# A change to a kernel

A Trainium2 kernel in raw Bass. Each change is traced through the code before it is run; then its result is given, and at the end why.

## The inputs

From the reference program:

~~~python
kernel_name = 'mk_gnn_resnorm_d4_gnn_r8_d2a9d0'
~~~

The reference program's inputs, by name, type and shape:

~~~text
x: float32 [512, 512]
src: int32 [16384]
dst: int32 [16384]
edge_weight: float32 [16384]
L0_gnn_Wqkv: float32 [1536, 512]
L0_gnn_bqkv: float32 [1536]
L0_gnn_Wo: float32 [512, 512]
L0_gnn_bo: float32 [512]
L0_gnn_W1: float32 [512, 512]
L0_gnn_b1: float32 [512]
L0_gnn_g1: float32 [512]
L0_gnn_beta1: float32 [512]
L0_gnn_g2: float32 [512]
L0_gnn_beta2: float32 [512]
L1_gnn_wc: float32 [512, 512]
L1_gnn_wn: float32 [512, 512]
L1_gnn_bias: float32 [512]
L2_gnn_Wq: float32 [512, 512]
L2_gnn_bq: float32 [512]
L2_gnn_Wk: float32 [512, 512]
L2_gnn_bk: float32 [512]
L2_gnn_Wv: float32 [512, 512]
L2_gnn_bv: float32 [512]
L2_gnn_Wo: float32 [512, 512]
L2_gnn_bo: float32 [512]
L2_gnn_W1: float32 [512, 1024]
L2_gnn_b1: float32 [1024]
L2_gnn_W2: float32 [1024, 512]
L2_gnn_b2: float32 [512]
L2_gnn_g1: float32 [512]
L2_gnn_be1: float32 [512]
L2_gnn_g2: float32 [512]
L2_gnn_be2: float32 [512]
L3_gnn_W: float32 [512, 1024]
L3_gnn_b: float32 [512]
~~~

## The kernel

This version passes the check below. Parts that the changes do not touch are left out, as marked.

~~~python
import concourse.bass as bass
from concourse import mybir
from contextlib import ExitStack
FP32 = mybir.dt.float32
BF16 = mybir.dt.bfloat16
FP16 = mybir.dt.float16
I32 = mybir.dt.int32
ALU = mybir.AluOpType
ACT = mybir.ActivationFunctionType
AX = mybir.AxisListType
P = 128
N = 512
D = 512
NB = N // P
H = 8
HD = D // H
E_ = 16384
NT = E_ // P
NG = NT // 2
WIN = 32
NWIN = N // WIN
GI = 4
NI = NG // GI
NEG = -1000000000.0
EPS = 1e-05
SCALE = HD ** -0.5
R = 4
NU = 2 * NB
UN = N // 2
UNIT_HEADS = [0, 2, 4, 6, 1, 3, 5, 7]
def ring_order():
    order = []
    def add(stage, index, engine):
        order.append(((stage,) + tuple(index), engine))
# ... lines 35 to 98 left out
ORDER = ring_order()
POS = {name: k for k, (name, _) in enumerate(ORDER)}
EMPTIED = {}
# ... lines 102 to 105 left out
def gnn_program(nc, a, out):
    ctx = ExitStack()
    with ctx:
        def sb(name, shape, dt=FP32):
            return ctx.enter_context(nc.sbuf_tensor(name, shape, dt))
        def sem(name):
            return ctx.enter_context(nc.semaphore(name))
        key_dram = nc.dram_tensor("key_scratch", [NT, P], FP32, kind="Internal").ap()
        X = sb("X", [P, NB, D])
        HH = sb("HH", [P, NB, D])
        RB = sb("RB", [P, NB, D])
        QB = sb("QB", [P, NB, N])
        KB = sb("KB", [P, NB, N])
        VB = sb("VB", [P, NB, D])
        WA = sb("WA", [P, 4, NB, D])
        XT = WA[:, 3, :, :]
        rhs = WA[:, :, :, :].rearrange("p w b n -> p (w b n)").bitcast(BF16).rearrange("p (t k n) -> p t k n", t=NT, k=4)
        WB = sb("WB", [P, NB, D])
        WC = sb("WC", [P, NB, D])
        A_SD = sb("A_SD", [P, NB, N])
        W_SD = sb("W_SD", [P, NB, N])
        G = sb("G", [P, E_])
        probs = G[:, :].rearrange("p (k n) -> p k n", n=N)
        wqkv2 = G[:, 0:6144].rearrange("p (w k n) -> p w k n", w=3, k=NB)
        wcn = G[:, 8192:12288].rearrange("p (w k n) -> p w k n", w=2, k=NB)
        w22 = G[:, 12288:16384].rearrange("p (k n) -> p k n", k=2 * NB)
        sT = G[:, 0:8192].rearrange("p (s h n) -> p s h n", s=4, h=H)
        max_tree = G[:, 8192:9216].rearrange("p (h n) -> p h n", h=4)
        sum_tree = G[:, 9216:11264].rearrange("p (s h n) -> p s h n", s=2, h=4)
        share = G[:, 11264:11520]
        FT = G[:, 0:4096].rearrange("p (f n) -> p f n", f=2 * NB)
        A_DS = WA[:, 0, :, :]
        B_DS = WA[:, 1, :, :]
        probsT = [XT, WA[:, 2, :, :]]
        vec = sb("vec", [P, 9, D])
        col = sb("col", [P, 6, NB])
        q0s = sb("q0s", [P, 2, NB])
        ident = sb("ident", [P, P])
        ones_row = sb("ones_row", [1, P])
        eps = sb("eps", [P, 1])
        st = sb("st", [P, 2, 8])
        mv = sb("mv", [P, 2, 2])
        sd = sb("sd", [P, 2, 1])
# ... lines 149 to 154 left out
        rc = sb("rc", [P, 2, NB])
        base_row = sb("base_row", [1, NG + 8])
        base_i = sb("base_i", [1, NG], I32)
        packed_i = sb("packed_i", [1, NI], I32)
        window_i = sb("window_i", [1, NWIN], I32)
        wide_i = sb("wide_i", [1, 1], I32)
        row = sb("row", [1, 4 * P])
        hf = HH[:, :, :].rearrange("p b n -> p (b n)")
        src_i = hf[:, 0:128].bitcast(I32)
        dst_i = hf[:, 128:256].bitcast(I32)
        nat = hf[:, 256:768].rearrange("p (k e) -> p k e", k=4)
        tr = sb("tr", [P, 4, NT + 2 * GI])
        minus_src = sb("minus_src", [P, NT + 2 * GI])
        srcT, dstT, ewT, keyT = (tr[:, k, :] for k in range(4))
        later_mask = hf[:, 768:1024]
        later = hf[:, 1024:1152]
        w_rest = hf[:, 1152:1280]
        dstrel = hf[:, 1280:1280 + NT]
        parts = hf[:, 1408:1408 + 3 * NT // 2].bitcast(BF16).rearrange("p (t k) -> p t k", k=3)
        iota_w = hf[:, 1620:1636].bitcast(FP16)
        mm = hf[:, 1636:1638]
        base_bc = hf[:, 1638:1638 + NG]
        one = sb("one", [P, 1])
        rf = RB[:, :, :].rearrange("p b n -> p (b n)")
        junk = rf[:, 0:1024].bitcast(BF16).rearrange("p (s e) -> p s e", s=2 * GI)
        distance = rf[:, 1024:1024 + (GI - 1) * N // 2].bitcast(FP16).rearrange("p (q n) -> p q n", q=GI - 1)
        oh = X[:, :, :].rearrange("p b n -> p (b n)").bitcast(BF16).rearrange("p (g t n) -> p g t n", g=4, t=2)
        iota_n = sb("iota_n", [P, N], FP16)
        cnt_g = sb("cnt_g", [P, GI, NB, WIN])
        bank = [ctx.enter_context(nc.psum_tensor(f"bank{i}", [P, 512], FP32)) for i in range(8)]
        ring = bank[4:8]
        group_bank = [bank[i][:, 0:NB * 2 * WIN].rearrange("p (b k n) -> p b k n", b=NB, k=2) for i in range(GI)]
        loads = {}
        def load_sem(name):
            loads[name] = sem("ld_" + name)
            return loads[name]
        ring_full = sem("ring_full")
        act_emptied = sem("act_emptied")
        dve_emptied = sem("dve_emptied")
        key_ready = sem("key_ready")
        key_stored = sem("key_stored")
        edges_float = sem("edges_float")
        tile_ranges = sem("tile_ranges")
        edges_turned = sem("edges_turned")
        ranges_turned = sem("ranges_turned")
        base_ready = sem("base_ready")
        base_spread = sem("base_spread")
        consts = sem("consts")
        zeroed = sem("zeroed")
        diag_set = sem("diag_set")
        compared = sem("compared")
        flags_done = sem("flags_done")
        dst_relative = sem("dst_relative")
        src_turned = sem("src_turned")
        windows_ready = sem("windows_ready")
        rhs_ready = sem("rhs_ready")
        onehot_act = sem("onehot_act")
        distance_ready = sem("distance_ready")
        rebuild_step = sem("rebuild_step")
        group_full = sem("group_full")
        count_ready = sem("count_ready")
        bias_cleared = sem("bias_cleared")
        group_folded = sem("group_folded")
        group_added = sem("group_added")
        bias_built = sem("bias_built")
        count_built = sem("count_built")
        dve_step = sem("dve_step")
        act_step = sem("act_step")
# ... lines 223 to 228 left out
        stats_ready = sem("stats_ready")
        std_ready = sem("std_ready")
        h_ready = sem("h_ready")
        x_ready = sem("x_ready")
        resid_ready = sem("resid_ready")
        degree_ready = sem("degree_ready")
        centered = sem("centered")
        soft_exp = sem("soft_exp")
        soft_sum = sem("soft_sum")
        soft_ready = sem("soft_ready")
        notadj_ready = sem("notadj_ready")
        out_stored = sem("out_stored")
        NADJ = sb("NADJ", [P, 2, UN])
        block = ctx.enter_context(nc.Block())
        def wait_emptied(eng, name):
            engine, count = EMPTIED[name]
            eng.wait_ge(act_emptied if engine == "A" else dve_emptied, count)
        def wait_full(eng, name):
            eng.wait_ge(ring_full, POS[name] + 1)
        def bank_of(name):
            return ring[POS[name] % R]
        def blocks(w):
            return w.rearrange("(k p) n -> p k n", p=P)
        all_loads = ["src", "dst", "ew", "xT", "wq0", "wk0", "wv0", "x", "wo0", "w10", "wcn", "bias1", "b3",
                     "col", "wqkv2", "wo2", "w12a", "w12b", "w22", "w3a", "w3b"] + VECTORS_0 + VECTORS_2 + \
# ... lines 254 to 259 left out
        def _(sp):
            def load(name, dst, src):
                sp.dma_start(dst, src).then_inc(loads[name], 16)
            def load_vector(name):
                load(name, vec[:, slot[name], :], a[name].partition_broadcast(P))
# ... lines 265 to 267 left out
            load("xT", XT[:, :, :], blocks(a["xT"]))
            load("wq0", WA[:, 0, :, :], blocks(a["wqkv0"][:, 0:D]))
            load("col", col[:, :, :], a["cols"].rearrange("p (g k) -> p g k", k=NB))
            sp.wait_ge(key_ready, 1)
            sp.dma_start(key_dram, nat[:, 3, :]).then_inc(key_stored, 16)
            load("wk0", WA[:, 1, :, :], blocks(a["wqkv0"][:, D:2 * D]))
            sp.wait_ge(key_stored, 16)
            flat = key_dram.rearrange("t e -> (t e)")
            for c in range(4):
                load(f"key{c}", G[:, c * 4096:(c + 1) * 4096], flat[c * 4096:(c + 1) * 4096].partition_broadcast(P))
                if c == 0:
                    load("wv0", WA[:, 2, :, :], blocks(a["wqkv0"][:, 2 * D:3 * D]))
                    load("bv0", vec[:, slot["bv0"], :], a["bqkv0"][2 * D:3 * D].partition_broadcast(P))
            load("wo0", WB[:, :, :], blocks(a["wo0"]))
# ... lines 282 to 294 left out
            load("wo2", WB[:, :, :], blocks(a["wo2"]))
            load("w3a", WA[:, 1, :, :], blocks(a["w3"][0:D, :]))
            load("w3b", WA[:, 2, :, :], blocks(a["w3"][D:2 * D, :]))
            load("w22", w22, a["w22"].rearrange("(k p) n -> p k n", p=P))
            wait_full(sp, ("W1", NB - 1))
# ... lines 300 to 303 left out
            for b in range(NB):
                sp.wait_ge(h_ready, 2 * NB + b + 1)
                sp.dma_start(out[b * P:(b + 1) * P, :], HH[:, b, :]).then_inc(out_stored, 16)
            sp.wait_ge(out_stored, 16 * NB)
        def tiles_of(c):
            return slice(0, NT) if c is None else slice(c * NT // 4, (c + 1) * NT // 4)
        def windows(eng, c, done=windows_ready):
            n = tiles_of(c).stop - tiles_of(c).start
            eng.tensor_tensor(rhs[:, tiles_of(c), 0, :],
                              iota_w.rearrange("p (k n) -> p k n", k=1).broadcast_to([P, n, WIN]),
                              dstrel[:, tiles_of(c)].rearrange("p (t k) -> p t k", k=1).broadcast_to([P, n, WIN]),
                              ALU.is_equal).then_inc(done, 1)
        def weights(eng, c, done=rhs_ready):
            t = tiles_of(c)
            n = t.stop - t.start
            if c is not None:
                eng.wait_ge(windows_ready, c + 1)
                eng.wait_ge(flags_done, c + 1)
            eng.tensor_tensor(rhs[:, t, 1:4, :], rhs[:, t, 0:1, :].broadcast_to([P, n, 3, WIN]),
                              parts[:, t, :].rearrange("p t (k n) -> p t k n", n=1).broadcast_to([P, n, 3, WIN]),
                              ALU.mult).then_inc(done, 1)
        @block.gpsimd
        def _(pool):
            steps = [0]
            def link(ins):
                steps[0] += 1
                ins.then_inc(pool_step, 1)
                pool.wait_ge(pool_step, steps[0])
            link(pool.memset(ident[:, :], 0.0))
            pool.affine_select(out=ident[:, :], in_=ident[:, :], compare_op=ALU.not_equal, fill=1.0, base=0,
                               pattern=[[-1, P]], channel_multiplier=1).then_inc(consts, 1)
            pool.memset(ones_row[:, :], 1.0).then_inc(consts, 1)
            pool.memset(eps[:, :], EPS).then_inc(consts, 1)
            pool.memset(one[:, :], 1.0).then_inc(consts, 1)
            pool.iota(iota_n[:, :], pattern=[[1, N]], base=0, channel_multiplier=0,
                      allow_small_or_imprecise_dtypes=True).then_inc(consts, 1)
            pool.iota(iota_w, pattern=[[1, WIN]], base=0, channel_multiplier=0,
                      allow_small_or_imprecise_dtypes=True).then_inc(consts, 1)
            link(pool.memset(later_mask, 1.0))
            pool.affine_select(out=later_mask, in_=later_mask, compare_op=ALU.is_gt, fill=0.0, base=0,
                               pattern=[[1, 2 * P]], channel_multiplier=-1).then_inc(consts, 1)
            pool.memset(A_SD[:, :, :], 0.0).then_inc(zeroed, 1)
            link(pool.memset(W_SD[:, :, :], NEG))
            for b in range(NB):
                pool.affine_select(out=W_SD[:, b, :], in_=W_SD[:, b, :], compare_op=ALU.not_equal, fill=0.0,
                                   base=b * P, pattern=[[-1, N]], channel_multiplier=1).then_inc(diag_set, 1)
            pool.iota(window_i[:, :], pattern=[[WIN, NWIN]], base=0, channel_multiplier=0).then_inc(zeroed, 1)
            pool.wait_ge(consts, 7)
            pool.wait_ge(src_turned, 1)
            for c in range(3):
                weights(pool, c)
            def add_counts(g, q, base):
                pool.wait_ge(count_ready, g + 1)
                pool.wait_ge(group_added, g + GI)
                win = A_SD[:, :, bass.ds(base, WIN)]
                pool.tensor_tensor(win, win, cnt_g[:, q, :, :], ALU.add).then_inc(group_added, 1)
            pool.wait_ge(base_ready, 1)
            pool.wait_ge(zeroed, 2)
            pool.engine_nop().then_inc(group_added, GI)
            wide = pool.value_load(wide_i[0:1, 0:1], min_val=0, max_val=1)
            with pool.If(wide < 1):
                with pool.Fori(0, NI) as i:
                    for q in range(GI):
                        base = pool.value_load(base_i[0:1, bass.ds(i * GI + q, 1)], min_val=0, max_val=N - WIN)
                        add_counts(i * GI + q, q, base)
            with pool.Else():
                with pool.Fori(0, NWIN) as w:
                    with pool.Fori(0, NI) as i:
                        for q in range(GI):
                            base = pool.value_load(window_i[0:1, bass.ds(w, 1)], min_val=0, max_val=N - WIN)
                            add_counts(w * NG + i * GI + q, q, base)
            pool.engine_nop().then_inc(count_built, 1)
            def resid(out_, x_, vector):
                pool.tensor_tensor(out_, x_, vec[:, slot[vector], :], ALU.add).then_inc(resid_ready, 1)
            pool.wait_ge(bias_built, 1)
            pool.wait_ge(loads["x"], 16)
            pool.wait_ge(loads["bo0"], 16)
            pool.wait_ge(loads["be20"], 16)
            for b in range(NB):
                resid(RB[:, b, :], X[:, b, :], "bo0")
            for b in range(NB):
                resid(QB[:, b, :], X[:, b, :], "be20")
            pool.wait_ge(loads["b10"], 16)
# ... lines 387 to 417 left out
        def _(act):
# ... lines 419 to 421 left out
            act.wait_ge(act_step, 2)
            def evac(name, dst, bias=None, scale=1.0, func=ACT.Identity, src=None):
                wait_full(act, name)
                src = bank_of(name)[:, :] if src is None else src(bank_of(name))
                if bias is None:
                    ins = act.activation(dst, src, ACT.Copy, scale=scale)
                else:
                    ins = act.activation(dst, src, func, bias=bias, scale=scale)
                ins.then_inc(act_emptied, 1)
            def turned(name, dst, b):
                evac(name, dst[:, :, b * P:(b + 1) * P], src=lambda t: t[:, :].rearrange("p (k n) -> p k n", k=NB))
            n_std = [0]
            def std():
                act.wait_ge(stats_ready, n_std[0] + 1)
                k = n_std[0] % 2
                act.activation(sd[:, k, :], mv[:, k, 1:2], ACT.Sqrt, bias=eps[:, :]).then_inc(std_ready, 1)
                n_std[0] += 1
# ... lines 439 to 442 left out
            def groups(q):
                return 2 if q == GI - 2 else 1
            def src_distance(t, q):
                act.activation(distance[:, q, :], iota_n[:, :], ACT.Abs, bias=minus_src[:, bass.ds(t, 1)]).then_inc(
                    distance_ready, groups(q))
            def src_onehot(count, q):
                act.wait_ge(distance_ready, count)
                act.activation(oh[:, q, 1, :], distance[:, q, :], ACT.Relu, bias=one[:, :],
                               scale=-1.0).then_inc(onehot_act, groups(q))
# ... lines 452 to 458 left out
            for h in range(H):
                for b in range(NB):
                    k = h * NB + b
                    if k % 8 == 0:
                        act.wait_ge(compared, 2 * GI + (k // 8 + 1) * (NT // 4))
                    evac(("S", h, b), probs[:, k, :])
            def take_counts(g, t_next, q):
                act.wait_ge(group_full, g + 1)
                act.wait_ge(group_added, g + 1)
                act.activation(cnt_g[:, q, :, :], group_bank[q][:, :, 0, :], ACT.Copy).then_inc(count_ready, 1)
                if q < GI - 1:
                    src_distance(t_next, q)
                    src_onehot(g + (GI + 1), q)
# ... lines 472 to 486 left out
            def exp0(h, b):
                k = h * NB + b
                act.wait_ge(row_max, k + 1)
                act.activation(probs[:, k, :], probs[:, k, :], ACT.Exp, bias=nmax[:, k:k + 1], scale=-1.0,
                               accum_out=psum_of[:, k:k + 1]).then_inc(exp_done, 1)
# ... lines 492 to 521 left out
            def exp2(u):
                act.wait_ge(centered, u + 1)
                act.activation(sT[:, u % 4, :, :], sT[:, u % 4, :, :], ACT.Exp).then_inc(soft_exp, 1)
# ... lines 525 to 551 left out
        def _(dve):
            steps = [0]
            def link(ins):
                steps[0] += 1
                ins.then_inc(dve_step, 1)
                dve.wait_ge(dve_step, steps[0])
# ... lines 558 to 567 left out
            link(dve.tensor_copy(row[:, 0:2 * P], bank[3][0:1, 0:2 * P]))
            link(dve.tensor_tensor(row[:, 2 * P:2 * P + NG], row[:, 0:P:2], row[:, 1:P:2], ALU.min))
            link(dve.tensor_tensor(row[:, 3 * P:3 * P + NG], row[:, P:2 * P:2], row[:, P + 1:2 * P:2], ALU.max))
            link(dve.tensor_scalar(base_row[:, 0:NG], row[:, 2 * P:2 * P + NG], float(N - WIN), None, ALU.min))
            link(dve.tensor_copy(base_i[:, :], base_row[:, 0:NG]))
            link(dve.tensor_scalar(base_i[:, :], base_i[:, :], 2, None, ALU.logical_shift_right))
            quarter = base_i[:, :].rearrange("p (i q) -> p i q", q=GI)
            link(dve.tensor_copy(packed_i[:, :], quarter[:, :, GI - 1]))
            for q in reversed(range(GI - 1)):
                link(dve.tensor_scalar(packed_i[:, :], packed_i[:, :], 7, None, ALU.logical_shift_left))
                link(dve.tensor_tensor(packed_i[:, :], packed_i[:, :], quarter[:, :, q], ALU.bitwise_or))
            link(dve.tensor_scalar(base_i[:, :], base_i[:, :], 2, None, ALU.logical_shift_left))
            link(dve.tensor_copy(base_row[:, 0:NG], base_i[:, :]))
            link(dve.tensor_tensor(row[:, 3 * P:3 * P + NG], row[:, 3 * P:3 * P + NG], base_row[:, 0:NG],
                                   ALU.subtract))
            link(dve.tensor_reduce(base_row[:, NG:NG + 1], row[:, 3 * P:3 * P + NG], AX.X, ALU.max))
            dve.tensor_scalar(wide_i[:, :], base_row[:, NG:NG + 1], float(WIN - 1), None,
                              ALU.is_gt).then_inc(base_ready, 1)
            dve.wait_ge(edges_turned, 1)
            link(dve.tensor_copy(tr[:, :, 0:NT], bank[2][:, :].rearrange("p (k t) -> p k t", k=4)))
            link(dve.tensor_copy(srcT[:, NT:NT + 2 * GI], srcT[:, 0:2 * GI]))
            dve.tensor_scalar(minus_src[:, :], srcT, -1.0, None, ALU.mult).then_inc(src_turned, 1)
            dve.engine_nop().then_inc(src_turned, 1)
            link(dve.tensor_copy(parts[:, 0:NT, 0], ewT[:, 0:NT]))
            link(dve.tensor_tensor(w_rest, ewT[:, 0:NT], parts[:, 0:NT, 0], ALU.subtract))
            link(dve.tensor_copy(parts[:, 0:NT, 1], w_rest))
            link(dve.tensor_tensor(w_rest, w_rest, parts[:, 0:NT, 1], ALU.subtract))
            link(dve.tensor_copy(parts[:, 0:NT, 2], w_rest))
            dve.wait_ge(base_spread, 1)
            link(dve.tensor_copy(base_bc, bank[3][:, 2 * P:2 * P + NG]))
            dve.tensor_tensor(dstrel.rearrange("p (g j) -> p g j", j=2),
                              dstT[:, 0:NT].rearrange("p (g j) -> p g j", j=2),
                              base_bc.rearrange("p (g j) -> p g j", j=1).broadcast_to([P, NG, 2]),
                              ALU.subtract).then_inc(dst_relative, 1)
            dve.wait_ge(consts, 7)
            dve.engine_nop().then_inc(compared, 2 * GI)
            for c in range(4):
                dve.wait_ge(loads[f"key{c}"], 16)
                with dve.Fori(0, NI // 4) as i:
                    t0 = i * (2 * GI) + c * (NT // 4)
                    dve.wait_ge(compared, t0 + 2 * GI)
                    for j in range(2 * GI):
                        width = P * (2 - j % 2)
                        dve.scalar_tensor_tensor(
                            out=junk[:, j, 0:width], in0=G[:, bass.ds((t0 + j) * P, width)],
                            scalar=keyT[:, bass.ds(t0 + j, 1)], in1=later_mask[:, 0:width],
                            op0=ALU.is_equal, op1=ALU.mult,
                            accum_out=later[:, bass.ds(t0 + j, 1)]).then_inc(compared, 1)
                wait_emptied(dve, (("QT", "KT", "V", "V")[c], NB - 1))
                dve.wait_ge(dst_relative, 1)
                windows(dve, c)
                done = slice(c * NT // 4, (c + 1) * NT // 4)
                dve.wait_ge(compared, (c + 1) * NT // 4 + 2 * GI)
                link(dve.tensor_scalar(later[:, done], later[:, done], 0.0, None, ALU.is_equal))
                now = parts[:, done, :]
                dve.tensor_tensor(now, now, later[:, done].rearrange("p (t k) -> p t k", k=1).broadcast_to(
                    [P, NT // 4, 3]), ALU.mult).then_inc(flags_done, 1)
            dve.wait_ge(flags_done, 4)
            dve.wait_ge(windows_ready, 4)
            weights(dve, 3)
            dve.wait_ge(diag_set, NB)
            dve.wait_ge(zeroed, 2)
            def src_onehot(t, q):
                for j in range(1 + q // (GI - 1)):
                    ins = dve.tensor_scalar(oh[:, q, j, :], iota_n[:, :], srcT[:, bass.ds(t + j, 1)], None,
                                            ALU.is_equal)
                return ins
            for q in range(GI):
                last = src_onehot(2 * q, q)
            last.then_inc(group_folded, GI)
            def fold(g, t_next, q, base):
                win = W_SD[:, :, bass.ds(base, WIN)]
                dve.wait_ge(count_ready, g + 1)
                dve.scalar_tensor_tensor(out=win, in0=cnt_g[:, q, :, :], scalar=0.0, in1=win,
                                         op0=ALU.is_equal, op1=ALU.mult).then_inc(bias_cleared, 1)
                src_onehot(t_next, q).then_inc(bias_cleared, 1)
                dve.wait_ge(bias_cleared, (g + 1) * 2)
                dve.tensor_tensor(win, win, group_bank[q][:, :, 1, :], ALU.add).then_inc(group_folded, 1)
                dve.wait_ge(group_folded, g + (GI + 1))
            wide = dve.value_load(wide_i[0:1, 0:1], min_val=0, max_val=1)
            with dve.If(wide < 1):
                with dve.Fori(0, NI) as i:
                    starts = dve.value_load(packed_i[0:1, bass.ds(i, 1)], min_val=0, max_val=(1 << 28) - 1)
                    for q in range(GI):
                        fold(i * GI + q, (i + 1) * (2 * GI) + 2 * q, q,
                             (((starts >> (7 * q)) & 127) * 4).with_bounds(min_val=0, max_val=N - WIN))
            with dve.Else():
                dve.wait_ge(rhs_ready, 4)
                dve.tensor_copy(dstrel, dstT[:, 0:NT]).then_inc(rebuild_step, 1)
                with dve.Fori(0, NWIN) as w:
                    dve.wait_ge(rebuild_step, w * 3 + 1)
                    windows(dve, None, rebuild_step)
                    dve.wait_ge(rebuild_step, w * 3 + 2)
                    weights(dve, None, rebuild_step)
                    with dve.Fori(0, NI) as i:
                        for q in range(GI):
                            fold(w * NG + i * GI + q, (i + 1) * (2 * GI) + 2 * q, q, w * WIN)
                    dve.tensor_scalar(dstrel, dstrel, float(WIN), None, ALU.subtract).then_inc(rebuild_step, 1)
            dve.engine_nop().then_inc(bias_built, 1)
            for b in range(NB):
# ... lines 668 to 670 left out
            def row_least(h, b):
                k = h * NB + b
                dve.tensor_tensor_reduce(out=probs[:, k, :], in0=probs[:, k, :], in1=B_DS[:, b, :],
                                         scale=-1.0, scalar=3.0e38, op0=ALU.add, op1=ALU.min,
                                         accum_out=nmax[:, k:k + 1]).then_inc(row_max, 1)
# ... lines 676 to 678 left out
            for h in range(H):
# ... lines 680 to 689 left out
                if h == 1:
# ... lines 691 to 695 left out
                    link(dve.reciprocal(rc[:, 0, :], cnt_s[:, :]))
                    link(dve.tensor_scalar(cnt_d[:, :], cnt_d[:, :], 1.0, None, ALU.max))
                    link(dve.reciprocal(rc[:, 1, :], cnt_d[:, :]))
            dve.wait_ge(exp_done, H * NB)
# ... lines 700 to 709 left out
            def stats(z):
                k = n_ln[0] % 2
                link(dve.bn_stats(st[:, k, 0:6], z))
                dve.bn_aggr(mv[:, k, :], st[:, k, 0:6]).then_inc(stats_ready, 1)
                dve.wait_ge(std_ready, n_ln[0] + 1)
                link(dve.reciprocal(rstd[:, k, :], sd[:, k, :]))
                n_ln[0] += 1
                return mv[:, k, 0:1], rstd[:, k, :]
            def norm(dst, z, done):
                mu, r = stats(z)
                dve.tensor_scalar(dst, z, mu, r, ALU.subtract, ALU.mult).then_inc(done, 1)
            def norm_affine(dst, z, gain, shift, after):
                mu, r = stats(z)
                link(dve.scalar_tensor_tensor(out=z, in0=z, scalar=mu, in1=vec[:, slot[gain], :],
                                              op0=ALU.subtract, op1=ALU.mult))
                return dve.scalar_tensor_tensor(out=dst, in0=z, scalar=r, in1=shift, op0=ALU.mult, op1=ALU.add)
            def take(name, dst, resid):
                wait_full(dve, name)
                dve.tensor_tensor(dst, bank_of(name)[:, :], resid, ALU.add).then_inc(dve_emptied, 1)
                wait_emptied(dve, name)
            def take_scaled(name, dst, scale, resid):
                wait_full(dve, name)
                dve.scalar_tensor_tensor(out=dst, in0=bank_of(name)[:, :], scalar=scale, in1=resid, op0=ALU.mult,
                                         op1=ALU.add).then_inc(dve_emptied, 1)
                wait_emptied(dve, name)
            for v in ("g10", "be10", "g20"):
                dve.wait_ge(loads[v], 16)
            for b in range(NB):
                dve.wait_ge(resid_ready, b + 1)
                take(("WO", b), HH[:, b, :], RB[:, b, :])
                norm_affine(HH[:, b, :], HH[:, b, :], "g10", vec[:, slot["be10"], :], None).then_inc(h_ready, 1)
            for b in range(NB):
                dve.wait_ge(resid_ready, 2 * NB + b + 1)
                take(("W1", b), HH[:, b, :], RB[:, b, :])
                link(norm_affine(X[:, b, :], HH[:, b, :], "g20", QB[:, b, :], None))
                norm(X[:, b, :], X[:, b, :], x_ready)
            for b in range(NB):
# ... lines 747 to 756 left out
            def center(u):
                x = sT[:, u % 4, :, :]
                if u:
                    dve.wait_ge(centered, u)
                wait_emptied(dve, ("ST", u, H // 2 - 1))
                link(dve.tensor_tensor(max_tree[:, :, :], x[:, 0:4, :], x[:, 4:8, :], ALU.max))
                link(dve.tensor_tensor(max_tree[:, 0:2, :], max_tree[:, 0:2, :], max_tree[:, 2:4, :], ALU.max))
                link(dve.tensor_tensor(max_tree[:, 0, :], max_tree[:, 0, :], max_tree[:, 1, :], ALU.max))
                dve.tensor_tensor(x, x, max_tree[:, 0:1, :].broadcast_to([P, H, UN]),
                                  ALU.subtract).then_inc(centered, 1)
            def weigh(u):
                e = sT[:, u % 4, :, :]
                edges = A_DS[:, u // 2, u % 2 * UN:(u % 2 + 1) * UN]
                if u >= 2:
                    dve.wait_ge(head_done, H + u - 2)
                dve.tensor_scalar(NADJ[:, u % 2, :], edges, 0.0, 1.0 / H, ALU.is_equal,
                                  ALU.mult).then_inc(notadj_ready, 1)
                dve.wait_ge(soft_sum, u + 1)
                link(dve.reciprocal(share, sum_tree[:, u % 2, 0, :]))
                link(dve.scalar_tensor_tensor(out=share, in0=edges, scalar=0.0, in1=share, op0=ALU.is_gt,
                                              op1=ALU.mult))
                dve.tensor_tensor(e, e, share.rearrange("p (h n) -> p h n", h=1).broadcast_to([P, H, UN]),
                                  ALU.mult).then_inc(soft_ready, 1)
                dve.wait_ge(soft_ready, u + 1)
# ... lines 781 to 787 left out
            for b in range(NB):
                dve.wait_ge(resid_ready, 4 * NB + b + 1)
                take(("WO2", b), HH[:, b, :], RB[:, b, :])
                norm_affine(HH[:, b, :], HH[:, b, :], "g12", vec[:, slot["be12"], :], None).then_inc(h_ready, 1)
            for b in range(NB):
                dve.wait_ge(resid_ready, 6 * NB + b + 1)
                take(("FF", b), HH[:, b, :], RB[:, b, :])
                link(norm_affine(X[:, b, :], HH[:, b, :], "g22", VB[:, b, :], None))
                norm(X[:, b, :], X[:, b, :], x_ready)
            for b in range(NB):
                dve.wait_ge(resid_ready, 7 * NB + b + 1)
                take(("Z1", b), RB[:, b, :], RB[:, b, :])
            for b in range(NB):
                take_scaled(("Z2", b), HH[:, b, :], rc[:, 1, b:b + 1], RB[:, b, :])
                norm(HH[:, b, :], HH[:, b, :], h_ready)
        @block.tensor
        def _(pe):
            def claim(name):
                k = POS[name]
                if k >= R:
                    wait_emptied(pe, ORDER[k - R][0])
                return bank_of(name)
            def product(name, lhs, rhs_, n_k=NB):
                t = claim(name)
                for k in range(n_k):
                    last = nc.tensor.matmul(t[:, :], lhs(k), rhs_(k), start=(k == 0), stop=(k == n_k - 1))
                last.then_inc(ring_full, 1)
            def turn(name, block_of):
                t = claim(name)
                for k in range(NB):
                    last = nc.tensor.transpose(t[:, k * P:(k + 1) * P], block_of(k), ident[:, :])
                last.then_inc(ring_full, 1)
            def cols(t, k, b):
                return t[:, k, b * P:(b + 1) * P]
            pe.wait_ge(consts, 7)
            pe.wait_ge(tile_ranges, 2)
            for k in range(2):
                last = nc.tensor.matmul(bank[3][0:1, k * P:(k + 1) * P], mm[:, k:k + 1], ident[:, :], start=True,
                                        stop=True)
            last.then_inc(ranges_turned, 1)
            pe.wait_ge(loads["ew"], 16)
            for k in range(4):
                last = nc.tensor.transpose(bank[2][:, k * P:(k + 1) * P], nat[:, k, :], ident[:, :])
            last.then_inc(edges_turned, 1)
            pe.wait_ge(base_ready, 1)
            nc.tensor.matmul(bank[3][:, 2 * P:2 * P + NG], ones_row[:, :], base_row[:, 0:NG], start=True,
                             stop=True).then_inc(base_spread, 1)
            pe.wait_ge(loads["xT"], 16)
            pe.wait_ge(loads["wq0"], 16)
            for b in range(NB):
                product(("QT", b), lambda k: cols(WA[:, 0, :, :], k, b), lambda k: XT[:, k, :])
            pe.wait_ge(loads["wk0"], 16)
            for b in range(NB):
                product(("KT", b), lambda k: cols(WA[:, 1, :, :], k, b), lambda k: XT[:, k, :])
            pe.wait_ge(loads["wv0"], 16)
            pe.wait_ge(loads["bv0"], 16)
            for b in range(NB):
                t = claim(("V", b))
                nc.tensor.matmul(t[:, :], ones_row[:, :], vec[0:1, slot["bv0"], :], start=True, stop=False)
                for k in range(NB):
                    last = nc.tensor.matmul(t[:, :], cols(XT, k, b), WA[:, 2, k, :], start=False, stop=(k == NB - 1))
                last.then_inc(ring_full, 1)
            wait_emptied(pe, ("KT", NB - 1))
            for h in range(H):
                r = slice((h % 2) * HD, (h % 2 + 1) * HD)
                for b in range(NB):
                    nc.tensor.matmul(claim(("S", h, b))[:, :], QB[r, h // 2, b * P:(b + 1) * P], KB[r, h // 2, :],
                                     start=True, stop=True).then_inc(ring_full, 1)
            def group(g, turn_rhs, q, rebuilt=None):
                if rebuilt is not None:
                    pe.wait_ge(rebuild_step, rebuilt)
                if q < GI - 1:
                    pe.wait_ge(onehot_act, g + 1)
                pe.wait_ge(group_folded, g + 1)
                gb = group_bank[q]
                for b in range(NB):
                    for j in range(2):
                        src1 = oh[:, q, j, b * P:(b + 1) * P]
                        t = 2 * q + j
                        nc.tensor.matmul(gb[:, b, :, :], src1, turn_rhs[:, t, 0:2, :], start=(j == 0), stop=False)
                        nc.tensor.matmul(gb[:, b, 1, :], src1, turn_rhs[:, t, 2, :], start=False, stop=False)
                        last = nc.tensor.matmul(gb[:, b, 1, :], src1, turn_rhs[:, t, 3, :], start=False, stop=(j == 1))
                last.then_inc(group_full, 1)
            pe.wait_ge(rhs_ready, 4)
            wide = pe.value_load(wide_i[0:1, 0:1], min_val=0, max_val=1)
            with pe.If(wide < 1):
                with pe.Fori(0, NG, GI) as g0:
                    g0 = g0.with_bounds(max_val=NG - GI)
                    turn_rhs = rhs[:, bass.ds(g0 * 2, 2 * GI), :, :]
                    for q in range(GI):
                        group(g0 + q, turn_rhs, q)
            with pe.Else():
                with pe.Fori(0, NWIN) as w:
                    with pe.Fori(0, NG, GI) as g0:
                        g0 = g0.with_bounds(max_val=NG - GI)
                        turn_rhs = rhs[:, bass.ds(g0 * 2, 2 * GI), :, :]
                        for q in range(GI):
                            group(w * NG + g0 + q, turn_rhs, q, w * 3 + 3)
            pe.wait_ge(bias_built, 1)
            for b in range(NB):
                turn(("BD", b), lambda k: cols(W_SD, k, b))
            pe.wait_ge(count_built, 1)
            for b in range(NB):
                turn(("AD", b), lambda k: cols(A_SD, k, b))
            wait_emptied(pe, ("V", NB - 1))
            for h in range(H):
                for b in range(NB):
                    pe.wait_ge(exp_done, h * NB + b + 1)
                    turn(("PT", h, b), lambda k: cols(probs, h * NB + b, k))
                wait_emptied(pe, ("PT", h, NB - 2))
                wait_emptied(pe, ("PT", h, NB - 1))
                for b in range(NB):
                    for m in range(NB):
                        last = nc.tensor.matmul(bank[b][:, h * HD:(h + 1) * HD],
                                                probsT[h % 2][:, m, b * P:(b + 1) * P],
                                                VB[:, m, h * HD:(h + 1) * HD], start=(m == 0), stop=(m == NB - 1))
                    if h == H - 1:
                        last.then_inc(out_full, 1)
                if h < H - 1:
                    last.then_inc(head_done, 1)
            for b in range(NB):
                pe.wait_ge(out_taken, b + 1)
# ... lines 910 to 945 left out
            def heads_out(u):
# ... lines 947 to 949 left out
                for j in range(2):
                    b = u % 2 * 2 + j
                    n = slice(j * P, (j + 1) * P)
                    def others(start, stop):
                        return nc.tensor.matmul(bank[b][:, :], NADJ[:, u % 2, n], VB[:, m, :], start=start,
                                                stop=stop, skip_group_check=True)
                    if m < NB - 1:
                        others(m == 0, False)
                    for i, h in enumerate(UNIT_HEADS):
                        last = nc.tensor.matmul(bank[b][:, h * HD:(h + 1) * HD], sT[:, u % 4, i, n],
                                                VB[:, m, h * HD:(h + 1) * HD], start=False, stop=False,
                                                skip_group_check=True)
                    if m == NB - 1:
                        others(False, True).then_inc(out_full, 1)
                if m < NB - 1:
                    last.then_inc(head_done, 1)
            wait_emptied(pe, ("KT2", NB - 1))
            wait_emptied(pe, ("QT2", NB - 1))
            for u in range(NU + 3):
                if u < NU:
                    m, n = u // 2, slice(u % 2 * UN, (u % 2 + 1) * UN)
                    for p in range(H // 2):
                        t = claim(("ST", u, p))
                        for i, h in enumerate(UNIT_HEADS[2 * p:2 * p + 2]):
                            r = slice((h % 2) * HD, (h % 2 + 1) * HD)
                            last = nc.tensor.matmul(t[:, i * UN:(i + 1) * UN], KB[r, h // 2, m * P:(m + 1) * P],
                                                    QB[r, h // 2, n], start=True, stop=True)
                        last.then_inc(ring_full, 1)
                if u == 3:
                    wait_emptied(pe, ("V2", NB - 1))
# ... lines 980 to 1015 left out
def kernel(x, src, dst, edge_weight, L0_gnn_Wqkv, L0_gnn_bqkv, L0_gnn_Wo, L0_gnn_bo, L0_gnn_W1, L0_gnn_b1,
# ... lines 1017 to 1022 left out
    def turned(w):
        return np.ascontiguousarray(np.asarray(w).T)
# ... lines 1025 to 1039 left out
    aps = {k[3:]: nc.dram_tensor(k, v.shape, mybir.dt.from_np(v.dtype), kind="ExternalInput").ap()
           for k, v in arrays.items()}
    out = nc.dram_tensor("out_x", (N, D), FP32, kind="ExternalOutput").ap()
# ... lines 1043 to 1046 left out
~~~

## The check

Each version is built for the chip and then run in the instruction-level simulator with its race detector on. The run must end, and the outputs must be finite and agree with the reference within bounds. A version can fail by a data race, a semaphore race, a deadlock, NaN or inf, wrong values, a read of memory that it has not written, or a refusal by the build. The simulator fills memory that was never written with NaN and refuses most reads of bytes that still belong to an earlier tile.

## Change 1, to the kernel above

~~~diff
--- before.py
+++ after.py
@@ -117,9 +117,10 @@
         QB = sb("QB", [P, NB, N])
         KB = sb("KB", [P, NB, N])
         VB = sb("VB", [P, NB, D])
-        WA = sb("WA", [P, 4, NB, D])
+        WAF = sb("WAF", [P, 4 * NB * D + 2 * GI * 2 * WIN])
+        WA = WAF[:, 0:4 * NB * D].rearrange("p (w b n) -> p w b n", w=4, b=NB)
         XT = WA[:, 3, :, :]
-        rhs = WA[:, :, :, :].rearrange("p w b n -> p (w b n)").bitcast(BF16).rearrange("p (t k n) -> p t k n", t=NT, k=4)
+        rhs = WAF[:, :].bitcast(BF16).rearrange("p (t k n) -> p t k n", t=NT + 2 * GI, k=4)
         WB = sb("WB", [P, NB, D])
         WC = sb("WC", [P, NB, D])
         A_SD = sb("A_SD", [P, NB, N])
@@ -133,6 +134,7 @@
         max_tree = G[:, 8192:9216].rearrange("p (h n) -> p h n", h=4)
         sum_tree = G[:, 9216:11264].rearrange("p (s h n) -> p s h n", s=2, h=4)
         share = G[:, 11264:11520]
+        NADJ = G[:, 11520:12032].rearrange("p (s n) -> p s n", s=2)
         FT = G[:, 0:4096].rearrange("p (f n) -> p f n", f=2 * NB)
         A_DS = WA[:, 0, :, :]
         B_DS = WA[:, 1, :, :]
@@ -175,12 +177,13 @@
         mm = hf[:, 1636:1638]
         base_bc = hf[:, 1638:1638 + NG]
         one = sb("one", [P, 1])
+        rhs_now = sb("rhs_now", [P, GI, 2, 4, WIN], BF16)
         rf = RB[:, :, :].rearrange("p b n -> p (b n)")
         junk = rf[:, 0:1024].bitcast(BF16).rearrange("p (s e) -> p s e", s=2 * GI)
         distance = rf[:, 1024:1024 + (GI - 1) * N // 2].bitcast(FP16).rearrange("p (q n) -> p q n", q=GI - 1)
         oh = X[:, :, :].rearrange("p b n -> p (b n)").bitcast(BF16).rearrange("p (g t n) -> p g t n", g=4, t=2)
         iota_n = sb("iota_n", [P, N], FP16)
-        cnt_g = sb("cnt_g", [P, GI, NB, WIN])
+        cnt_g = hf[:, 256:768].rearrange("p (q b n) -> p q b n", q=GI, b=NB)
         bank = [ctx.enter_context(nc.psum_tensor(f"bank{i}", [P, 512], FP32)) for i in range(8)]
         ring = bank[4:8]
         group_bank = [bank[i][:, 0:NB * 2 * WIN].rearrange("p (b k n) -> p b k n", b=NB, k=2) for i in range(GI)]
@@ -207,6 +210,7 @@
         dst_relative = sem("dst_relative")
         src_turned = sem("src_turned")
         windows_ready = sem("windows_ready")
+        rhs_set = sem("rhs_set")
         rhs_ready = sem("rhs_ready")
         onehot_act = sem("onehot_act")
         distance_ready = sem("distance_ready")
@@ -238,7 +242,6 @@
         soft_ready = sem("soft_ready")
         notadj_ready = sem("notadj_ready")
         out_stored = sem("out_stored")
-        NADJ = sb("NADJ", [P, 2, UN])
         block = ctx.enter_context(nc.Block())
         def wait_emptied(eng, name):
             engine, count = EMPTIED[name]
@@ -352,26 +355,39 @@
             pool.wait_ge(src_turned, 1)
             for c in range(3):
                 weights(pool, c)
-            def add_counts(g, q, base):
+                if c == 0:
+                    pool.memset(rhs[:, NT:NT + 2 * GI, :, :], 0.0)
+                    pool.wait_ge(rhs_ready, 1)
+                    for q in range(GI):
+                        pool.tensor_copy(rhs_now[:, q, :, :, :], rhs[:, 2 * q:2 * q + 2, :, :]).then_inc(rhs_set, 1)
+            def set_rhs(t, q):
+                pool.tensor_copy(rhs_now[:, q, :, :, :], rhs[:, bass.ds(t, 2), :, :]).then_inc(rhs_set, 1)
+            def add_counts(g, t_next, q, base):
                 pool.wait_ge(count_ready, g + 1)
+                set_rhs(t_next, q)
                 pool.wait_ge(group_added, g + GI)
                 win = A_SD[:, :, bass.ds(base, WIN)]
                 pool.tensor_tensor(win, win, cnt_g[:, q, :, :], ALU.add).then_inc(group_added, 1)
             pool.wait_ge(base_ready, 1)
             pool.wait_ge(zeroed, 2)
             pool.engine_nop().then_inc(group_added, GI)
+            pool.wait_ge(rhs_ready, 4)
             wide = pool.value_load(wide_i[0:1, 0:1], min_val=0, max_val=1)
             with pool.If(wide < 1):
                 with pool.Fori(0, NI) as i:
                     for q in range(GI):
                         base = pool.value_load(base_i[0:1, bass.ds(i * GI + q, 1)], min_val=0, max_val=N - WIN)
-                        add_counts(i * GI + q, q, base)
+                        add_counts(i * GI + q, (i + 1) * (2 * GI) + 2 * q, q, base)
             with pool.Else():
                 with pool.Fori(0, NWIN) as w:
+                    for q in range(GI):
+                        pool.wait_ge(rebuild_step, w * 3 + 3)
+                        pool.wait_ge(rhs_set, w * (NG + GI) + (GI + q))
+                        set_rhs(w * 0 + 2 * q, q)
                     with pool.Fori(0, NI) as i:
                         for q in range(GI):
                             base = pool.value_load(window_i[0:1, bass.ds(w, 1)], min_val=0, max_val=N - WIN)
-                            add_counts(w * NG + i * GI + q, q, base)
+                            add_counts(w * NG + i * GI + q, (i + 1) * (2 * GI) + 2 * q, q, base)
             pool.engine_nop().then_inc(count_built, 1)
             def resid(out_, x_, vector):
                 pool.tensor_tensor(out_, x_, vec[:, slot[vector], :], ALU.add).then_inc(resid_ready, 1)
@@ -853,9 +869,8 @@
                 for b in range(NB):
                     nc.tensor.matmul(claim(("S", h, b))[:, :], QB[r, h // 2, b * P:(b + 1) * P], KB[r, h // 2, :],
                                      start=True, stop=True).then_inc(ring_full, 1)
-            def group(g, turn_rhs, q, rebuilt=None):
-                if rebuilt is not None:
-                    pe.wait_ge(rebuild_step, rebuilt)
+            def group(g, rhs_count, q):
+                pe.wait_ge(rhs_set, rhs_count)
                 if q < GI - 1:
                     pe.wait_ge(onehot_act, g + 1)
                 pe.wait_ge(group_folded, g + 1)
@@ -863,26 +878,23 @@
                 for b in range(NB):
                     for j in range(2):
                         src1 = oh[:, q, j, b * P:(b + 1) * P]
-                        t = 2 * q + j
-                        nc.tensor.matmul(gb[:, b, :, :], src1, turn_rhs[:, t, 0:2, :], start=(j == 0), stop=False)
-                        nc.tensor.matmul(gb[:, b, 1, :], src1, turn_rhs[:, t, 2, :], start=False, stop=False)
-                        last = nc.tensor.matmul(gb[:, b, 1, :], src1, turn_rhs[:, t, 3, :], start=False, stop=(j == 1))
+                        nc.tensor.matmul(gb[:, b, :, :], src1, rhs_now[:, q, j, 0:2, :], start=(j == 0), stop=False)
+                        nc.tensor.matmul(gb[:, b, 1, :], src1, rhs_now[:, q, j, 2, :], start=False, stop=False)
+                        last = nc.tensor.matmul(gb[:, b, 1, :], src1, rhs_now[:, q, j, 3, :], start=False,
+                                                stop=(j == 1))
                 last.then_inc(group_full, 1)
-            pe.wait_ge(rhs_ready, 4)
             wide = pe.value_load(wide_i[0:1, 0:1], min_val=0, max_val=1)
             with pe.If(wide < 1):
                 with pe.Fori(0, NG, GI) as g0:
                     g0 = g0.with_bounds(max_val=NG - GI)
-                    turn_rhs = rhs[:, bass.ds(g0 * 2, 2 * GI), :, :]
                     for q in range(GI):
-                        group(g0 + q, turn_rhs, q)
+                        group(g0 + q, g0 + q + 1, q)
             with pe.Else():
                 with pe.Fori(0, NWIN) as w:
                     with pe.Fori(0, NG, GI) as g0:
                         g0 = g0.with_bounds(max_val=NG - GI)
-                        turn_rhs = rhs[:, bass.ds(g0 * 2, 2 * GI), :, :]
                         for q in range(GI):
-                            group(w * NG + g0 + q, turn_rhs, q, w * 3 + 3)
+                            group(w * NG + g0 + q, w * (NG + GI) + g0 + (GI + q + 1), q)
             pe.wait_ge(bias_built, 1)
             for b in range(NB):
                 turn(("BD", b), lambda k: cols(W_SD, k, b))
~~~

### Trace

1. Hunks in order.
   - WA becomes a view of the new `WAF`, which is 8192+512 fp32 wide. `rhs` gains 2*GI = 8 tiles past NT.
   - `NADJ` becomes a view of G[11520:12032]; its own buffer goes in a later hunk.
   - `rhs_now` is new. `cnt_g` becomes a view of hf[256:768].
   - The semaphore `rhs_set` is new.
   - Pool: a memset of the extra tiles, a wait on `rhs_ready`, four copies, `set_rhs` in `add_counts`, a wait `rhs_ready` 4, and a refill at each wide window.
   - PE: `group` waits on `rhs_set` and reads `rhs_now`; the waits on `rhs_ready` 4 and on `rebuild_step` are gone.

2. Shapes. `WAF` holds 8704 fp32, which is 17408 bf16, and (128+8)*4*32 = 17408. `WA` takes the first 8192, as before. `rhs_now` is 4*2*4*32 bf16 = 2048 bytes and the pad is 2048 bytes. The removed `NADJ` and `cnt_g` were 2048 bytes each, so the growth is zero.

3. Does `NADJ` at G[11520:12032] meet live data? `share` ends at 11520 and `w22` begins at 12288. `wcn` covers 8192 to 12288, so it overlaps. `center(u)` waits `wait_emptied(dve, ("ST", u, H // 2 - 1))` and writes `max_tree` in the same `wcn` range. The ST products come on PE after KT2 and QT2 are emptied, and the skill page on TensorE states that matmuls complete in program order. `weigh` follows on DVE. The exact order of the `wcn` products lies in left-out lines; the printed waits show no conflict. Reuse by unit u is held by `dve.wait_ge(head_done, H + u - 2)`, unchanged.

4. `cnt_g` over `nat`: who still reads `nat` when `take_counts` first writes? PE transposes `nat` ahead of every group, and ACT waits `group_full`. The key store reads nat[:,3]; SP waits `key_stored` before the key loads, DVE waits those loads, then gives `last.then_inc(group_folded, GI)`, which PE waits for. Both readers precede the first ACT write. At the other end, HH's next write in the printed lines is `take(("WO", b), ...)`, behind the AD turns, which wait `count_built`. The neighbours at hf[768:] are untouched. This overlay holds.

5. Narrow-path counts. The four initial copies bring `rhs_set` to 4. Group 0 waits for 1, group 3 for 4. `add_counts(0)` waits `count_ready` 1, hence PE has finished group 0, and its `set_rhs(8, 0)` gives 5, which is what group 4 awaits. Middle trip i=8, q=1: g=33, the copy of tiles 74 and 75 gives 38, and group 37 waits for 38. Last trip i=15, q=3: t_next = 134, slice 134:136, inside 136. The last four copies read the zeroed pad. Overwriting `rhs_now[:, q]` is held by `pool.wait_ge(count_ready, g + 1)` standing before `set_rhs`.

6. Wide-path counts. One window adds 4 refills and 64 copies, so 68 = NG+GI. Refill q waits w*68+4+q, exactly the prior total. The first group waits w*68+5, the value after refill 0; group 4 waits w*68+9, the value after the first `add_counts`. `rebuild_step` w*3+3 is the count after that window's `weights`. The next rebuild writes tiles 0:128 after folds that depend on groups which needed every real copy; only pad copies may still run. No cycle appears.

7. Could late copies read WA after DVE overwrites it with BD? `bias_built` may come while copies for groups 60 to 63 are still outstanding. Those read tiles 128 to 135, at floats 8192 to 8703 of `WAF`, beyond WA. The removed PE wait for `rhs_ready` 4 is replaced by Pool's own wait before its loop, carried to PE by `rhs_set` from value 5 on.

8. The pad memset carries no increment. Is it finished before its first read? It stands before `weights(pool, 1)` and `weights(pool, 2)`, which have increments. The skill page on GPSIMD says each core k serves partitions 16k to 16k+15 of every instruction and that cores may run apart; the copy reads only its own partitions, and `pool.wait_ge(rhs_ready, 4)` includes the later Pool increments. With SBUF operands, the memset and copies also suit Pool.

9. The initial copies. Pool's line is `pool.wait_ge(rhs_ready, 1)`, directly after `weights(pool, 0)` and the memset. Its purpose is that quarter 0's products have landed before `rhs[:, 2 * q:2 * q + 2, :, :]` is read. Which instructions increment `rhs_ready`? `weights(pool, c)` for c = 0, 1, 2, and also `weights(dve, 3)`: four increments from two engines. At this wait Pool has issued only c=0.

10. Is the DVE increment ordered after this wait? Before `weights(dve, 3)` DVE waits the key loads, the emptied QT, KT and V, `dst_relative`, `compared`, `flags_done` 4 and `windows_ready` 4. The last four are DVE's own increments; the ring ones come from ACT draining PE. `consts` 7 comes from Pool, but ahead of every `weights`. The waits on `diag_set` and `zeroed` stand after `weights(dve, 3)`, and they too concern earlier Pool work. Nothing in that chain requires `weights(pool, 0)` to have completed or Pool's wait to have passed.

11. So `rhs_ready` can become 1 through DVE while `weights(pool, 0)` is unfinished or even unstarted on the engine. The wait then passes on the wrong increment, and the copies are not ordered behind the multiply that writes tiles 0 to 7. On an ordinary schedule Pool is likely first, since DVE still has three quarters of comparisons to do; that likelihood is timing and not an ordering. The earlier kernel had only waits for 4 on this semaphore, the complete total, which no mix of increments could satisfy early. The wait for 1 is therefore new in kind.

12. Other new waits: `rhs_set` is incremented by Pool alone, and Pool waits for 4 of `rhs_ready` as a full total. Neither has a second source that could satisfy it early.

13. Weighing. Overlays, bounds, counts and space hold. The remaining fault is `pool.wait_ge(rhs_ready, 1)`, which either Pool's c=0 or DVE's c=3 increment can meet. Numbers would probably be right on the simulated timing, so the race detector is where this should surface, and as a semaphore race before any data race on `rhs`. Forecast: the version fails with a semaphore race on `rhs_ready`, unless the detector takes only the observed order.

Verdict before the run: it fails with a semaphore race (chance of passing: 19 in 100).

### Result

The version failed with a semaphore race.

~~~text
SemaphoreRace: DVE (I-2044) increments semaphore 120:rhs_ready from 3 to 4 and is not ordered after Pool (I-142)'s wait for it >= 1, which can be met by Pool (I-139) (incremented it to 1) and also by this update: on hardware the wait may pass after either.
~~~

## Trying a fix

Steps 9 to 11 found this: DVE's I-2044 is `weights(dve, 3)`, and Pool's I-142 is `pool.wait_ge(rhs_ready, 1)`, meant for I-139, `weights(pool, 0)`. DVE's increment must follow I-139's; a DVE wait supplies that while keeping the total of 4.

~~~diff
--- before.py
+++ after.py
@@ -641,4 +641,5 @@
             dve.wait_ge(flags_done, 4)
             dve.wait_ge(windows_ready, 4)
+            dve.wait_ge(rhs_ready, 1)
             weights(dve, 3)
             dve.wait_ge(diag_set, NB)
~~~

DVE's increment now follows the one Pool's wait counts, so it cannot meet that wait early. Pool's later increments follow its own wait, so they are safe for the new DVE wait too. No cycle arises: `weights(pool, 0)` needs only `windows_ready` 1 and `flags_done` 1, both given earlier. Totals stay as they were. The remaining risk is a hidden fault, perhaps the pad memset without an increment or an overlay resting on left-out lines. Chance of passing: 86 in 100.

The patched version passed the check.

The run confirms that the added DVE wait orders its increment and that the printed program ends correctly; no chip run was made. It cures the fault, giving up overlap of DVE's c = 3 multiply with Pool's c = 0. "DVE's increment must follow I-139's" is too strict: following Pool's wait would also serve. "needs only `windows_ready` 1 and `flags_done` 1" omits `consts` 7 and `src_turned` 1, both independent of the new wait.

## Why change 1 failed

An increment that a `>=` wait did not count is safe when it is ordered after the wait, or after the increments that the wait counted. The message names the first order; the patch supplies the second. Before the change, the printed waits on `rhs_ready` asked for 4, the full total.

Harm on a chip is unclear: product and copy use the same Q7 cores, and the Trainium skill's GPSIMD page describes stale reads across different cores.

The trace in hindsight. Steps 9 to 11 decided it, and they hold. The message bears out step 11's expectation that Pool would come first in the simulated order; it does not say whether the numbers were right, which step 13 thought probable. The counts recheck: group 37 waits for 38, the last slice is 134:136, and a window adds 68. Steps 3, 4 and 7 rest in part on left-out lines (the `wcn` products, other readers of `nat`, the BD drain), as does step 10 for which engine empties the ring tiles. On step 8, the patched version keeps the pad memset without an increment and passed. That fits the view that Pool's later increments cover it, but no run tested the point alone.

To carry over. When a change adds a wait for a partial count on an existing semaphore, list every engine that increments it: a wait for the full total can be sound where a wait for 1 can be met by another engine's unordered increment.
